# A change to a kernel

A Trainium2 kernel in raw Bass. Each change is traced through the code before it is run; then its result is given, and at the end why.

## The inputs

The reference program's inputs, by name, type and shape:

~~~text
x: float32 [1, 4096, 512]
ctx_1024: float32 [1, 3202, 512]
g_xattn: float32 [1]
g_ffn: float32 [1]
L0_xattn_w_sim: float32 [1536]
L0_xattn_b_sim: float32 [1]
L0_xattn_W_qv: float32 [2048, 512]
L0_xattn_b_qv: float32 [512]
L0_ffn_w_router: float32 [512, 8]
L0_ffn_b_router: float32 [8]
L0_ffn_w1: float32 [8, 512, 2048]
L0_ffn_b1: float32 [8, 2048]
L0_ffn_w2: float32 [8, 2048, 512]
L0_ffn_b2: float32 [8, 512]
~~~

## The kernel

This version passes the check below. Parts that the changes do not touch are left out, as marked.

~~~python
from contextlib import ExitStack
import concourse.bass as bass
from concourse import mybir
ALU = mybir.AluOpType
ACT = mybir.ActivationFunctionType
F32 = mybir.dt.float32
F16 = mybir.dt.float16
I32 = mybir.dt.int32
U32 = mybir.dt.uint32
AX = mybir.AxisListType
RMAX = bass.bass_isa.ReduceOp.max
P = 128
# ... lines 13 to 61 left out
    CH = 8
# ... lines 63 to 67 left out
        self.E, self.D, self.F = E, D, F = w1.shape
        self.KD, self.KF = D // P, F // P
        take, _ = cutter(arena[:, at:])
        self.w1s = take([2, self.KD * F], F16)
        self.w2s = None
        self.raw = take([self.KD * F], F32)
        self.b1n, self.b1T = take([P], F32), take([P], F32)
        self.mw, self.mw4, self.mb = take([1], F32), take([4], F32), take([1], F32)
        self.wp2, self.s1, self.s2, self.inv1, self.inv2, self.hb, self.hp2, self.sh = (
            take([1], F32) for _ in range(8))
        self.en, self.order = take([E], F32), take([E], U32)
        self.fullest, self.which, self.turn = take([8], F32), take([8], U32), take([E], F32)
# ... lines 80 to 99 left out
        D, F, KF = self.D, self.F, self.KF
# ... lines 101 to 115 left out
    def max_part(self, dve, u, c):
        dve.wait_ge(self.raw_loaded[c], 16 * (u + 1))
        n = self.KD * self.F // 4
        s = Steps(dve, self.mx_step, u, 5)
        s.n = c
        s.step(dve.tensor_reduce(self.mw4[:, c:c + 1], self.raw[:, c * n:(c + 1) * n], AX.X, ALU.max,
                                 apply_absolute_value=True))
        if c == 3:
            s.wait()
            s.step(dve.tensor_reduce(self.mw, self.mw4, AX.X, ALU.max))
# ... lines 126 to 154 left out
    def low_part(self, dve, u, c, second):
        n = self.KD * self.F // self.CH
        w, sc = self.split(second)
        dve.wait_ge(self.s_hi, self.CH * u + c + 1)
        dve.scalar_tensor_tensor(out=w[:, 1, c * n:(c + 1) * n], in0=self.raw[:, c * n:(c + 1) * n],
                                 scalar=sc[:, 0:1], in1=w[:, 0, c * n:(c + 1) * n], op0=ALU.mult,
                                 op1=ALU.subtract).then_inc(self.s_lo, 1)
class FirstHalf:
    def __init__(self, nc, st, ps, arena, ew, rows, spare):
        def sem(name):
            return st.enter_context(nc.semaphore(name))
        self.ew, self.rows = ew, rows
        self.CAP = CAP = rows.shape[0] // ew.E
        self.HALF = CAP // 2
        KD, KF = ew.KD, ew.KF
        take, off = cutter(arena[:, :EARLY])
        self.hT = take([KF, 2, CAP], F16)
# ... lines 172 to 176 left out
        self.h32 = [take([CAP], F32, spare + v * CAP) for v in range(2)]
        self.psA = [ps[:, n, 0:self.HALF] for n in (0, 1, 6, 7)]
        self.xt_loaded = [[sem(f"xt_loaded_{h}_{r}") for r in range(2)] for h in range(2)]
        self.done, self.g_done, self.hi, self.lo = (sem(n) for n in ("a_done", "a_gelu", "a_hi", "a_lo"))
    def turn_rows(self, sp, e, h):
        CAP, HALF, D = self.CAP, self.HALF, self.ew.D
# ... lines 183 to 186 left out
    def chunk(self, pe, f):
        ew, KD = self.ew, self.ew.KD
        if f == 0:
            pe.wait_ge(ew.s_lo, ew.CH)
        if f >= 4:
            pe.wait_ge(self.g_done, f - 3)
        for s, r in ((0, 0), (1, 0), (0, 1)):
            if f == 0 and s == 0:
                pe.wait_ge(self.xt_loaded[0][r], 16)
            for k in range(KD):
                mm = pe.matmul(self.psA[f % 4], ew.w1s[:, s, k * ew.F + f * P:k * ew.F + (f + 1) * P],
                               self.XT[:, r, k, 0:self.HALF],
                               start=(k + s + r == 0), stop=(k == KD - 1 and r == 1))
        mm.then_inc(self.done, 1)
    def gelu(self, act, f, e):
        ew, half = self.ew, slice(0, self.HALF)
# ... lines 203 to 219 stand in the diff
            return st.enter_context(nc.semaphore(name))
        self.w_qv, self.b_qv, self.g_x, self.g_f, self.w_r, self.b_r, self.hc = w_qv, b_qv, g_x, g_f, w_r, b_r, hc
        self.D = D = w_qv.shape[1]
        self.KD = KD = D // P
        self.FT = FT = 3 * KD
        E = w_r.shape[1]
        take, off = cutter(arena)
        self.Wt = take([FT, 2, D], F16)
# ... lines 228 to 232 left out
        self.scores = off[0]
# ... lines 234 to 257 left out
    def load_x(self, sp, x, b, v):
        sp.dma_start(self.x2[v], x[bass.ds(b * 256, 256), :].rearrange("(q p) d -> p q d", p=P))\
            .then_inc(self.x_loaded[v], 16)
# ... lines 261 to 266 left out
    def load_weights(self, eng, n):
        part = slice(n * self.KD, (n + 1) * self.KD)
        eng.dma_start(self.W[n], self.w_qv.rearrange("(c p) d -> p c d", p=P)[:, part, :])\
           .then_inc(self.w_loaded[n], 16)
# ... lines 271 to 355 left out
    def low(self, dve, n):
        k = self.ORDER[n]
        dve.wait_ge(self.w_hi, n + 1)
        dve.scalar_tensor_tensor(out=self.Wt[:, k, 1, :], in0=self.W[k // self.KD][:, k % self.KD, :],
                                 scalar=self.sc3[:, k // self.KD:k // self.KD + 1],
                                 in1=self.Wt[:, k, 0, :], op0=ALU.mult, op1=ALU.subtract).then_inc(self.w_lo, 1)
def attention(nc, st, ps, arena, cst, x, ctx, w_sim, b_sim, feats, rows, hc_out, mg):
    D = x.shape[1]
    KD = D // P
    NI, J = x.shape[0], ctx.shape[0]
    IB = 256
    NB = NI // IB
    QT = IB // P
    U = NI // P
    JT = -(-J // P)
    FT = mg.FT
    JR = J - (JT - 1) * P
    TC = 4
    CW = TC * P
    NC = -(-J // CW)
    TILES = [(TC * c, min(TC * c + TC, JT)) for c in range(NC)]
    COLS = [(CW * c, min(CW * c + CW, J)) for c in range(NC)]
    NPAIR = JT // 2
# ... lines 379 to 385 stand in the diff
    qT = take([QT, 2 * KD, P], F16)
    assert off[0] == mg.queries
    qh = take([QT, 2, D], F16)
    eh = take([QT, 2, D], F16)
    w23b = take([2, D], F32)
    w1b = take([D], F32)
    row0 = take([D], F32)
    assert off[0] == mg.scores
    S = take([2, J + -J % 4], F32)
# ... lines 395 to 399 left out
    PT = take([LAST, 2 * TC, P], F16)
# ... lines 401 to 410 left out
    ew, ewt = take([U], F32), take([QT], F32)
# ... lines 412 to 415 left out
    m, neg, R = take([2], F32), take([2], F32), take([2], F32)
    lt, tz, rw, new, npool, wt = take([1], F32), take([2], F32), take([2], F32), take([1], F32), take([1], F32), take([1], F32)
    zero, bs = take([1], F32), take([1], F32)
# ... lines 419 to 423 left out
    rowbuf = (row0, hq)
    psS = [ps[:, n, :] for n in range(4)]
    psO = [ps[:, 4 + n, :] for n in range(2)]
# ... lines 427 to 433 stand in the diff
        return st.enter_context(nc.semaphore(name))
    made, tail_zero, tail_loaded, setup, eye = (sem(s) for s in ("made", "tail_zero", "tail_loaded", "setup", "eye"))
    w23_loaded, w1_loaded = sem("w23_loaded"), sem("w1_loaded")
    ctx_loaded = [sem(f"ctx_loaded_{c}") for c in range(NC)]
    c_sum, n_done, g_step, common = (sem(s) for s in ("c_sum", "n_done", "g_step", "common"))
    v_step, v_done = sem("v_step"), sem("v_done")
    c_hi, c_lo, c_tail, ct_done = (sem(s) for s in ("c_hi", "c_lo", "c_tail", "ct_done"))
    ct_out = [sem(f"ct_out_{v}") for v in range(2)]
    ct_turned = {c: sem(f"ct_turned_{c}") for c in range(1, NC)}
# ... lines 443 to 445 left out
    row_step, row_hi, q0_done, q0_ready = (sem(s) for s in ("row_step", "row_high", "q0_done", "q0_ready"))
    q_turned = [sem(f"q_turned_{q}") for q in range(QT)]
    qk_done, scores_ready, max_done, m_step, exp_done, hi_done, p_ready, l_step, av_done = (
        sem(s) for s in ("qk_done", "scores_ready", "max_done", "m_step", "exp_done", "hi_done", "p_ready",
# ... lines 450 to 457 left out
    mg.f_lo, mg.f_all = f_lo, 2 * U
    LK, EK = 3 * QT + 1, QT + 1
    RK, MK, GK, HK = 3, 2, 4, 7
    COPIES = (0, 32, 64)
    AHEAD = 5
    UNIT0 = FIRST[0][LAST] + 1
# ... lines 464 to 467 left out
    def sync(sp):
        def load_x(b):
            if not isinstance(b, int) or b:
                sp.wait_ge(x_loaded, 16 * b)
                apart(sp, sp_passed)
            sp.dma_start(xs[:, bass.ds(b % XR, 1)].rearrange("p o q d -> p (o q) d"),
                         x[bass.ds(b * IB, IB), :].rearrange("(q p) d -> p q d", p=P)).then_inc(x_loaded, 16)
        def load_ctx(c):
            a, z = TILES[c]
            z = min(z, JT - 1)
            sp.dma_start(raw[:, a:z, :], ctx[a * P:z * P, :].rearrange("(j p) d -> p j d", p=P))\
                .then_inc(ctx_loaded[c], 16)
# ... lines 480 to 513 left out
        def load_early(n):
            if n == 0:
                for q in range(QT):
                    sp.wait_ge(q_turned[q], 16 * (NB - 1))
                sp.wait_ge(row_step, RK * U)
                sp.wait_ge(e_out, 16 * NB)
            mg.load_weights(sp, n)
# ... lines 521 to 531 stand in the diff
                    store_e(1)
                if c == 3 and loads:
                    if not first:
                        sp.wait_ge(acc_step, 2 * (u - 2))
                        apart(sp, sp_passed)
# ... lines 537 to 544 stand in the diff
                blank_rows(*piece)
            if last:
                load_second()
            for c in range(NC):
                if not last:
# ... lines 550 to 556 left out
        def load_first():
            for v in range(2):
                sp.wait_ge(f_out[v], 16 * (U // 2 - 1))
            mg.load_feats(sp, feats, 0, 0)
            mg.load_x(sp, x, 0, 0)
        def load_second():
            for v in range(2):
                sp.wait_ge(f_out[v], 16 * (U // 2))
            sp.wait_ge(p_ready, NC * U)
            mg.load_feats(sp, feats, 1, 1)
            mg.load_x(sp, x, 1, 1)
        for v in range(2):
            sp.sem_inc(f_out[v], 16)
        load_x(0)
        sp.dma_start(w23b, w_sim[D:3 * D].rearrange("(n d) -> n d", n=2).partition_broadcast(P))\
# ... lines 572 to 587 stand in the diff
        store_e(0)
        for c in range(NC):
# ... lines 590 to 599 left out
        body(NB, last=True, norms=False, loads=False)
        store_f(U - 1, 1)
        for v in range(2):
            sp.wait_ge(f_out[v], 16 * (U // 2 + 1))
# ... lines 604 to 618 left out
    def vector(dve):
        def norm_stats(b):
            s = Steps(dve, ln_step, b, LK)
            dve.wait_ge(x_loaded, 16 * b + 16)
            for q in range(QT):
                s.step(dve.bn_stats(stats[:, q, :], xrow(b, q)))
            s.wait()
            apart(dve, dve_passed)
            for q in range(QT):
                s.step(dve.bn_aggr(mv[:, q, :], stats[:, q, :]))
        def norm(b):
            s = Steps(dve, ln_step, b, LK)
            s.n = 2 * QT
            dve.wait_ge(ln_sd, b + 1)
            s.link(dve.reciprocal(rs, sd))
            for q in range(QT):
                s.step(dve.tensor_scalar(xrow(b, q), xrow(b, q), mv[:, q, 0:1], rs[:, q:q + 1],
                                         ALU.subtract, ALU.mult))
        def norm_lo(b):
            for q in range(QT):
                dve.wait_ge(ln_hi, QT * b + q + 1)
                dve.tensor_tensor(eh[:, q, 1, :], xrow(b, q), eh[:, q, 0, :], ALU.subtract).then_inc(ln_lo, 1)
# ... lines 641 to 655 left out
        def query_rows(u, b, q, row, at):
            s = Steps(dve, row_step, u, RK, at)
            if not isinstance(u, int) or u:
                s.wait()
            dve.wait_ge(ln_step, LK * (b + 1))
            s.link(dve.scalar_tensor_tensor(out=row, in0=xrow(b, q), scalar=qrow[:, 0:1], in1=w23b[:, 1, :],
                                            op0=ALU.mult, op1=ALU.mult))
            s.step(dve.scalar_tensor_tensor(out=row, in0=w23b[:, 0, :], scalar=qscale[:, 0:1], in1=row,
                                            op0=ALU.mult, op1=ALU.add))
        def query_lo(u, q, row):
            dve.wait_ge(row_hi, u + 1)
            dve.tensor_tensor(qh[:, q, 1, :], row, qh[:, q, 0, :], ALU.subtract).then_inc(row_step, 1)
# ... lines 668 to 677 left out
        def common_scale():
            s = Steps(dve, common, 0, 4)
            dve.wait_ge(g_step, GK * NC)
            s.link(dve.tensor_reduce(gmax, gp2, AX.X, ALU.max))
            s.link(dve.tensor_scalar(gms.bitcast(I32), gmax.bitcast(I32), -1, float((254 + TOP) << 23),
                                     ALU.mult, ALU.add))
            s.step(dve.tensor_scalar(pscale, gp2, gms[:, 0:1], P_SCALE * 2.0 ** -TOP, ALU.mult, ALU.mult))
            dve.wait_ge(c_sum, NC)
            s.step(dve.tensor_reduce(vmax, csum, AX.X, ALU.max))
# ... lines 687 to 695 left out
        def split_low(p):
            dve.wait_ge(c_hi, p + 1)
            dve.scalar_tensor_tensor(out=ctxN[:, 2 * p:2 * p + 2, 1, :], in0=raw[:, 2 * p:2 * p + 2, :],
                                     scalar=gscale[:, 2 * p // TC:2 * p // TC + 1],
                                     in1=ctxN[:, 2 * p:2 * p + 2, 0, :], op0=ALU.mult, op1=ALU.subtract)\
               .then_inc(c_lo, 1)
        def turned(j):
            dve.wait_ge(ct_done, j + 1)
            dve.tensor_copy(ctxT[:, :, j * P:(j + 1) * P], psT[j % 2]).then_inc(ct_out[j % 2], 1)
# ... lines 705 to 708 left out
        def chunk_max(n, par, c):
            dve.wait_ge(scores_ready, n + 1)
            dve.tensor_reduce(mxc[:, par, c:c + 1], slot(par, c), AX.X, ALU.max).then_inc(max_done, 1)
        def row_max(u, par, count):
            s = Steps(dve, m_step, u, MK)
            dve.wait_ge(max_done, count)
            s.link(dve.tensor_reduce(m[:, par:par + 1], mxc[:, par, :], AX.X, ALU.max))
            s.step(dve.tensor_scalar(neg[:, par:par + 1], m[:, par:par + 1], -1.0, None, ALU.mult))
# ... lines 717 to 762 left out
        def half(b, i, first=False, last=False, norms=True):
# ... lines 764 to 766 left out
            for c in range(NC):
# ... lines 768 to 791 left out
                if norms and not i:
# ... lines 793 to 796 left out
                    if c == 4:
                        norm_lo(b + 1)
                    if c == 5:
                        norm_weight(b + 1)
                if first and not i:
                    if c == 0:
                        norm_lo(1)
                    if c == 1:
                        norm_weight(1)
# ... lines 806 to 814 stand in the diff
            if not (last and i):
                row_sum(u - 1, old)
            if not last:
                row_max(u, par, NC * (u + 1))
# ... lines 819 to 826 left out
        def total_rows():
            dve.wait_ge(hc_done, 1)
            dve.tensor_copy(wtot, psH[:, KD:KD + 1]).then_inc(hc_all, 1)
            dve.tensor_copy(hc, psH[:, 0:KD]).then_inc(hc_all, 1)
# ... lines 831 to 843 left out
        s.link(dve.tensor_scalar(qp2.bitcast(I32), bound.bitcast(I32), EXPONENT, None, ALU.bitwise_and))
        s.link(dve.tensor_scalar(qscale.bitcast(I32), qp2.bitcast(I32), -1, float((254 + TOP) << 23),
# ... lines 846 to 913 stand in the diff
        pool_top(0, 0, 0)
        value_scale()
        pool_rows(0, 0, 0)
        row_sum(0, 0)
        half(1, 0, first=True)
        half(1, 1, first=True)
        with dve.Fori(2, NB - 1) as b:
            half(b, 0)
# ... lines 922 to 932 left out
    def scalar(act):
        def squares(c):
            a, z = TILES[c]
            act.wait_ge(ctx_loaded[c], 16)
            if c == LAST:
                act.wait_ge(tail_loaded, 16 * len(COPIES))
            if c:
                act.wait_ge(c_sum, c)
            act.activation(junk[:, 0:(z - a) * D], raw[:, a:z, :].rearrange("p j d -> p (j d)"), ACT.Square,
                           accum_out=csum[:, c:c + 1]).then_inc(c_sum, 1)
        def split_high(p):
            act.wait_ge(g_step, GK * (2 * p // TC) + 3)
            if p >= 2:
# ... lines 946 to 951 stand in the diff
                act.wait_ge(q_turned[q], 8 * (u - q) - 16)
            act.copy(qh[:, q, 0, :], row).then_inc(row_hi, 1)
        def norm_sd(b):
            act.wait_ge(ln_step, LK * b + 2 * QT)
            act.activation(sd, mv[:, :, 1], ACT.Sqrt, bias=lneps[:, 0:1], scale=1 / LN_SCALE ** 2)\
               .then_inc(ln_sd, 1)
        def norm_hi(b):
            if not isinstance(b, int) or b:
                act.wait_ge(e_out, 16 * b)
            for q in range(QT):
                act.wait_ge(ln_step, LK * b + 2 * QT + 2 + q)
                act.copy(eh[:, q, 0, :], xrow(b, q)).then_inc(ln_hi, 1)
        def scores(n, bank, par, c, freed=None):
            act.wait_ge(qk_done, n + 1)
            if freed is not None:
                act.wait_ge(p_ready, freed)
            w = COLS[c][1] - COLS[c][0]
            act.activation(slot(par, c), psS[bank][:, 0:w], ACT.Identity, bias=zero[:, 0:1],
                           scale=sinv[:, c:c + 1]).then_inc(scores_ready, 1)
# ... lines 971 to 997 left out
        def output_highs(u, q):
            for n, v in enumerate((hq, ehs)):
# ... lines 1000 to 1002 left out
                act.copy(feat[:, q, n, 0, :], v).then_inc(f_hi, 1)
        def half(b, i, first=False, last=False, norms=True):
            u = 2 * b + i
            par, old = i, 1 - i
            for c in range(NC):
# ... lines 1008 to 1015 left out
                if norms and not i:
                    if c == 3:
                        norm_sd(b + 1)
                    if c == 4:
# ... lines 1020 to 1026 stand in the diff
                if first and not i and c == 0:
                    norm_hi(1)
        def total_weight():
            act.wait_ge(hc_all, 2)
            act.activation(f, tz[:, 0:1], ACT.Exp, bias=ngt[:, 0:1]).then_inc(f_ready, 1)
# ... lines 1032 to 1082 stand in the diff
        query_high(3, 1, row0, RK * 3 + 2)
        probabilities(0, 0, 6)
        pool_weight(0)
        half(1, 0, first=True)
        half(1, 1, first=True)
        with act.Fori(2, NB - 1) as b:
            half(b, 0)
# ... lines 1090 to 1099 left out
    def tensor(pe):
        def sums(c):
            pe.wait_ge(c_sum, c + 1)
            if c >= 2:
                pe.wait_ge(g_step, GK * (c - 2) + 1)
            pe.matmul(psN[c % 2][:, c:c + 1], onesf, csum[:, c:c + 1], start=True, stop=True).then_inc(n_done, 1)
        def turn(j):
            pe.wait_ge(c_lo, j // 2 + 1)
            if j >= 2:
                pe.wait_ge(ct_out[j % 2], j // 2)
            for s in range(2):
                for k in range(KD):
                    mm = pe.transpose(psT[j % 2][:, s * KD + k, :], ctxN[:, j, s, k * P:(k + 1) * P], ident)
            mm.then_inc(ct_done, 1)
        def turn_query(q, out):
            pe.wait_ge(row_step, 2 * QT + q + 1)
            for s in range(2):
                for k in range(KD):
                    mm = pe.transpose(out[:, s * KD + k, :], qh[:, q, s, k * P:(k + 1) * P], ident)
# ... lines 1119 to 1126 stand in the diff
        def scores(bank, q, c):
            a, z = COLS[c]
            out = psS[bank][:, 0:z - a]
            for k in range(KD):
                for s, r in ((0, 0), (0, 1), (1, 0)):
                    mm = pe.matmul(out, qT[:, q, s * KD + k, :], ctxT[:, r * KD + k, a:z],
                                   start=(k == 0 and s + r == 0), stop=(k == KD - 1 and s == 1))
            mm.then_inc(qk_done, 1)
        def products(u, q, c, first=False):
# ... lines 1136 to 1139 left out
            for j in range(a, z):
                if j == JT - 1:
                    mm = pe.matmul(psO[q], PTl[:, 2, :], ctxN[:, j, 0, :], start=False, stop=True)
                    continue
                for s, r in ((0, 0), (0, 1), (1, 0)):
                    turned = PT[:, c, s * TC + j - a, :] if c < LAST else PTl[:, s, :]
                    mm = pe.matmul(psO[q], turned, ctxN[:, j, r, :], start=(j + s + r == 0), stop=False)
            mm.then_inc(av_done, 1)
        def half(b, i, first=False, last=False):
            u = 2 * b + i
            for c in range(NC):
                if not last:
                    if c == 0:
                        pe.wait_ge(q_turned[i], 16 * b)
                    pe.wait_ge(scores_ready, NC * u + c - 1)
                    scores(c % 4, i, c)
# ... lines 1156 to 1162 stand in the diff
                if last and i and c == 2:
                    pe.wait_ge(hc_all, 3)
                    for k in range(KD):
                        pe.matmul(psH[:, k:k + 1], acc[:, k * P:(k + 1) * P], f, start=True, stop=True)
                    pe.matmul(psH[:, KD:KD + 1], onesf, fw, start=True, stop=True).then_inc(hc_done, 1)
# ... lines 1168 to 1203 stand in the diff
        half(1, 0, first=True)
        half(1, 1, first=True)
        with pe.Fori(2, NB) as b:
            half(b, 0)
            half(b, 1)
        for i in range(2):
            half(NB, i, last=True)
        pe.wait_ge(scores_ready, NC * U)
        for q in range(QT):
            mg.merge(pe, q, psY_first)
        pe.wait_ge(acc_step, 2 * U)
    return sync, gpsimd, vector, scalar, tensor
def merge_and_route(nc, st, ps, arena, cst, x, feats, rows, x1_out, mg, ew, fh):
    D = x.shape[1]
    KD = D // P
    NI = x.shape[0]
    IB = 256
    NB, QT = NI // IB, IB // P
    E = ew.E
    CAP = rows.shape[0] // E
# ... lines 1224 to 1273 left out
    y_step, sd_done, hi_done, turned, xt_ready, logits, e_done, r_step, counted = (sem(s) for s in (
        "y_step", "sd_done", "row_hi", "turned", "xt_ready", "logits", "e_done", "r_step",
        "counted"))
# ... lines 1277 to 1285 left out
    RK = R1 + 20 + QT
# ... lines 1287 to 1356 left out
    def vector(dve):
# ... lines 1358 to 1445 left out
        def route_1_of(c):
            s = route_1(RK * c, slice(0, QT), c + 1)
            assert s.n == R1
        def route_2_of(c):
            s = Steps(dve, r_step, c, RK)
            s.n = R1
            s = route_2(s, slice(c * QT, (c + 1) * QT), slice(0, QT), c, c + 1, c + 1)
            assert s.n == RK, (s.n, RK)
# ... lines 1454 to 1478 left out
        dve.tensor_reduce(ew.mb, ew.b1n, AX.X, ALU.max, apply_absolute_value=True).then_inc(ew.init, 1)
        dve.wait_ge(ew.b1_turned, 1)
        dve.tensor_copy(ew.b1T, psB).then_inc(ew.init, 1)
        for b in range(1, NB - 1):
            body(b)
            for c in MAXES.get(b, ()):
                ew.max_part(dve, 0, c)
            for c in SPLITS.get(b, ()):
                ew.low_part(dve, 0, c, False)
            if b == SCALED:
                dve.wait_ge(ew.en_made, 1)
# ... lines 1490 to 1505 stand in the diff
            act.copy(xT[:, q].rearrange("p s k i -> p (s k) i"), psR[q]).then_inc(xt_ready, 1)
        def exp_of(c):
            act.wait_ge(r_step, RK * c + 3 + 2 * QT)
            act.activation(ex, lgx, ACT.Exp).then_inc(e_done, 1)
        def body(b):
# ... lines 1511 to 1521 left out
            for q in range(QT):
                act.activation(halves[r][:, q, 0:D], x2[v][:, q, :], ACT.Identity, bias=shift[:, q:q + 1],
                               scale=rs[:, q:q + 1]).then_inc(hi_done, 1)
# ... lines 1525 to 1540 left out
    def tensor(pe):
# ... lines 1542 to 1571 left out
        def counts(c):
            pe.wait_ge(r_step, RK * c + R1)
            pe.matmul(psK[:, 0:QT, :], tri, mask, start=True, stop=True)
            pe.matmul(psK[:, QT:2 * QT, :], ones, mask, start=True, stop=True).then_inc(counted, 1)
# ... lines 1576 to 1585 left out
            merge(b, v, 1, 0, 6, old)
            router(b - 1)
            merge(b, v, 1, 6, FT, old)
# ... lines 1589 to 1605 stand in the diff
            for i in range(NR):
                body(NR * m + 2 + i, i % 2, 2 * m + 1 + i // 2, (1 + i) % NR)
# ... lines 1608 to 1611 left out
def experts(nc, st, ps, arena, cst, ew, fh, b2, rows, out, sent, rows_sent):
    E, D, F, KD, KF, CH, SK = ew.E, ew.D, ew.F, ew.KD, ew.KF, ew.CH, ew.SK
    CAP = rows.shape[0] // E
    ST = CAP // P
    HALF = CAP // 2
# ... lines 1617 to 1619 left out
    hT, XT, h32, xt_loaded = fh.hT, fh.XT, fh.h32, fh.xt_loaded
# ... lines 1621 to 1625 left out
    w1s = ew.w1s
# ... lines 1627 to 1630 left out
    b1T, en, inv1, inv2, sh, s_step, s_lo = ew.b1T, ew.en, ew.inv1, ew.inv2, ew.sh, ew.s_step, ew.s_lo
    psH = ps[:, 0:4, 0:HALF].rearrange("p (v h) i -> p v h i", h=2)
    psO, psL = ps[:, 4:6, :], ps[:, 6:8, 0:D // 2]
    def sem(name):
        return st.enter_context(nc.semaphore(name))
    info_loaded, a_step, last_made = sem("info_loaded"), sem("a_step"), sem("last_made")
    h_done, g_done, h_hi, h_lo = (sem(s) for s in ("h_done", "g_done", "h_hi", "h_lo"))
    o_done, o_bias, o_scaled, added, b2_loaded = (sem(s) for s in (
        "o_done", "o_bias", "o_scaled", "added", "b2_loaded"))
# ... lines 1640 to 1646 stand in the diff
                .then_inc(info_loaded, 16)
        def load_b2(e):
            sp.dma_start(b2b, b2[bass.ds(e, 1), :].partition_broadcast(P).rearrange("p o d -> p (o d)"))\
# ... lines 1650 to 1656 left out
        with sp.Fori(0, E - 1) as n:
# ... lines 1658 to 1661 left out
            sp.wait_ge(s_lo, CH * (2 * n + 2))
# ... lines 1663 to 1697 left out
    def vector(dve):
        def weights_of(e):
# ... lines 1700 to 1703 left out
            s.link(dve.tensor_tensor(da, info[:, :, 1], info[:, :, 2], ALU.subtract))
            s.link(dve.tensor_tensor(da, da, eq, ALU.mult))
            s.link(dve.tensor_tensor(al[0], da, info[:, :, 2], ALU.add))
        def keep_weights(e):
            s = Steps(dve, a_step, e, AK)
            s.n = 5
            s.step(dve.tensor_copy(al[1], al[0]))
# ... lines 1711 to 1729 stand in the diff
                if f == 14:
                    dve.wait_ge(added, 16 * ST * e)
                    keep_weights(e)
                if f < 4:
                    ew.max_part(dve, 2 * e + 1, f)
# ... lines 1735 to 1738 left out
                dve.wait_ge(h_hi, n + 1)
                dve.scalar_tensor_tensor(out=hT[:, f, 1, :], in0=h32[f % 2], scalar=sh[:, 0:1],
                                         in1=hT[:, f, 0, :], op0=ALU.mult, op1=ALU.subtract).then_inc(h_lo, 1)
# ... lines 1742 to 1777 left out
    def scalar(act):
        def second_half():
            half = slice(HALF, CAP)
# ... lines 1781 to 1792 stand in the diff
            ex = ew.expert(act, e)
            for f in range(KF):
                n = e * KF + f
# ... lines 1796 to 1798 left out
                if f >= 2:
                    act.wait_ge(h_lo, n - 1)
                act.activation(h32[f % 2].rearrange("p (h i) -> p h i", h=2), psH[:, f % 2], ACT.Gelu,
                               bias=b1T[:, bass.ds(ex * KF + f, 1)], scale=inv1[:, 0:1]).then_inc(g_done, 1)
                act.wait_ge(g_done, n + 1)
                act.mul(hT[:, f, 0, :], h32[f % 2], sh[:, 0:1]).then_inc(h_hi, 1)
                if 5 <= f < 5 + CH:
                    ew.high_part(act, 2 * e + 1, f - 5, True)
        def layer_2(e, more=True):
            for t in range(ST if more else TL):
# ... lines 1809 to 1815 left out
                act.mul(oa[t % 2], o32[t % 2], al[1][:, t:t + 1]).then_inc(o_scaled, 1)
# ... lines 1817 to 1824 left out
        act.mul(o32[TL % 2], b2b, al[1][:, TL:TL + 1]).then_inc(last_made, 1)
    def tensor(pe):
# ... lines 1827 to 1840 stand in the diff
            pe.wait_ge(s_lo, CH * (2 * e + 1))
            for f in range(KF):
                n = e * KF + f
                if f >= 2:
                    pe.wait_ge(g_done, n - 1)
                for h in range(2):
                    for s, r in ((0, 0), (1, 0), (0, 1)):
                        if f == 0 and s == 0:
                            pe.wait_ge(xt_loaded[h][r], 16 * (e + 1))
                        for k in range(KD):
                            mm = pe.matmul(psH[:, f % 2, h, :], w1s[:, s, k * F + f * P:k * F + (f + 1) * P],
                                           XT[:, r, k, h * HALF:(h + 1) * HALF],
                                           start=(k + s + r == 0), stop=(k == KD - 1 and r == 1))
                mm.then_inc(h_done, 1)
        def layer_2(e, tiles):
            pe.wait_ge(s_lo, CH * (2 * e + 2))
# ... lines 1857 to 1888 left out
def gated_layer(nc, x, ctx, g_x, g_f, w_sim, b_sim, w_qv, b_qv, w_r, b_r, w1, b1, w2, b2, out):
    x, ctx, out = (a.rearrange("o n d -> (o n) d") for a in (x, ctx, out))
    NI, D = x.shape
    E = w_r.shape[1]
    CAP = max(1, int(1.25 * NI / E))
    ROW = D + 4
    with ExitStack() as st:
        def sbuf(name, shape, dtype):
            return st.enter_context(nc.sbuf_tensor(name, shape, dtype))[:]
        arena = sbuf("arena", [P, 52400], F32)
# ... lines 1899 to 1902 left out
        ps = st.enter_context(nc.psum_tensor("ps", [P, 8, 512], F32))
        feats = nc.dram_tensor("feats", [NI, 3, 2, D], F16, kind="Internal").ap()
        rows = nc.dram_tensor("rows", [E * CAP, ROW], F32, kind="Internal").ap()
        mg = MergeOperands(nc, st, arena, SMALL, NI // 256, w_qv, b_qv, g_x, g_f, w_r, b_r, hc)
        sp_1, pool_1, dve_1, act_1, pe_1 = attention(nc, st, ps, arena[:, :SMALL], cst, x, ctx, w_sim, b_sim, feats,
                                                    rows, hc, mg)
        ew = ExpertWeights(nc, st, arena, EARLY, w1, b1, w2)
        fh = FirstHalf(nc, st, ps, arena, ew, rows, mg.queries)
# ... lines 1911 to 1955 left out
~~~

## The check

Each version is built for the chip and then run in the instruction-level simulator with its race detector on. The run must end, and the outputs must be finite and agree with the reference within bounds. A version can fail by a data race, a semaphore race, a deadlock, NaN or inf, wrong values, a read of memory that it has not written, or a refusal by the build. The simulator fills memory that was never written with NaN and refuses most reads of bytes that still belong to an earlier tile.

## Change 1, to the kernel above

~~~diff
--- before.py
+++ after.py
@@ -203,17 +203,22 @@
         act.wait_ge(self.done, f + 1)
         if f == 0:
             act.wait_ge(ew.s_step, ew.SK)
-        if f >= 2:
-            act.wait_ge(self.lo, f - 1)
-        act.activation(self.h32[f % 2][:, half], self.psA[f % 4], ACT.Gelu, bias=ew.b1T[:, bass.ds(e * ew.KF + f, 1)],
-                       scale=ew.inv1[:, 0:1]).then_inc(self.g_done, 1)
-        act.wait_ge(self.g_done, f + 1)
-        act.mul(self.hT[:, f, 0, half], self.h32[f % 2][:, half], ew.sh[:, 0:1]).then_inc(self.hi, 1)
+        if f % 2 == 0 and f >= 4:
+            act.wait_ge(self.lo, f - 2)
+        buf = self.h32[f // 2 % 2]
+        act.activation(buf[:, f % 2 * self.HALF:(f % 2 + 1) * self.HALF], self.psA[f % 4], ACT.Gelu,
+                       bias=ew.b1T[:, bass.ds(e * ew.KF + f, 1)], scale=ew.inv1[:, 0:1]).then_inc(self.g_done, 1)
+        if f % 2:
+            act.wait_ge(self.g_done, f + 1)
+            act.mul(self.hT[:, f - 1:f + 1, 0, half], buf.rearrange("p (f i) -> p f i", f=2), ew.sh[:, 0:1])\
+               .then_inc(self.hi, 2)
     def low(self, dve, f):
         half = slice(0, self.HALF)
-        dve.wait_ge(self.hi, f + 1)
-        dve.scalar_tensor_tensor(out=self.hT[:, f, 1, half], in0=self.h32[f % 2][:, half], scalar=self.ew.sh[:, 0:1],
-                                 in1=self.hT[:, f, 0, half], op0=ALU.mult, op1=ALU.subtract).then_inc(self.lo, 1)
+        dve.wait_ge(self.hi, f + 2)
+        dve.scalar_tensor_tensor(out=self.hT[:, f:f + 2, 1, half],
+                                 in0=self.h32[f // 2 % 2].rearrange("p (f i) -> p f i", f=2),
+                                 scalar=self.ew.sh[:, 0:1], in1=self.hT[:, f:f + 2, 0, half], op0=ALU.mult,
+                                 op1=ALU.subtract).then_inc(self.lo, 2)
 class MergeOperands:
     def __init__(self, nc, st, arena, at, NB, w_qv, b_qv, g_x, g_f, w_r, b_r, hc):
         def sem(name):
@@ -379,7 +384,9 @@
     LAST = NC - 1
     XR = 4
     BLANKS = 3
-    FIRST = ((0, 1, 2, 3, 5, 7, 8), (4, 6, 9, 10, 11, 12, 13))
+    FIRST = ((1, 2, 4, 5, 8, 9, 10), (0, 3, 6, 7, 11, 12, 13))
+    MAXES0 = 11
+    PET = 6
     assert TILES[LAST][1] - TILES[LAST][0] == 2 and JT == 2 * NPAIR
     take, off = cutter(arena)
     ctxT = take([2 * KD, JT * P], F16)
@@ -427,7 +434,7 @@
     psN = [ps[:, 4 + n, 0:NC] for n in range(2)]
     psV = ps[:, 7, 0:P]
     psT = [ps[:, 6 + n, :].bitcast(F16).rearrange("p (k i) -> p k i", i=P) for n in range(2)]
-    psQ = ps[:, 3, :].bitcast(F16).rearrange("p (k i) -> p k i", i=P)
+    psQ = [ps[:, 3 - n, :].bitcast(F16).rearrange("p (k i) -> p k i", i=P) for n in range(2)]
     psY_first = ps[:, 2:4, :]
     psX, psH = ps[:, 0, 0:P], ps[:, 1, 0:KD + 1]
     def sem(name):
@@ -521,11 +528,14 @@
         def body(b, first=False, last=False, norms=True, loads=True, piece=None, early=False):
             u = 2 * b
             for c in range(NC):
+                if last and c == 0:
+                    sp.wait_ge(qk_done, NC * U)
+                    mg.load_weights(sp, 2)
                 turn_p(u - 1, c)
-                if last and c in (1, 2):
-                    if c == 1:
-                        sp.wait_ge(qk_done, NC * U)
-                    mg.load_weights(sp, c + 1)
+                if last and c == 1:
+                    mg.load_weights(sp, 3)
+                if last and c == 3:
+                    load_first()
                 if c == 1 and not first and not last:
                     turn_q(u + 1, 1)
                 if c == 2 and first:
@@ -537,8 +547,6 @@
                     load_x(b + 2)
                 if c == 4 and not first:
                     store_f(u - 3, 1)
-                if last and c == 4:
-                    load_first()
                 if c == 5 and norms:
                     store_e(b + 1)
             if piece is not None:
@@ -572,16 +580,15 @@
             .then_inc(w23_loaded, 16)
         load_ctx(0)
         load_ctx(1)
-        sp.dma_start(w1b, w_sim[0:D].partition_broadcast(P)).then_inc(w1_loaded, 16)
-        sp.dma_start(bs, b_sim.partition_broadcast(P)).then_inc(w1_loaded, 16)
-        load_ctx(2)
-        load_x(1)
-        for c in range(3, NC):
+        for c in range(2, NC):
             load_ctx(c)
         sp.wait_ge(tail_zero, 1)
         for r in COPIES:
             sp.dma_start(raw[r:r + JR, JT - 1, :], ctx[(JT - 1) * P:J, :]).then_inc(tail_loaded, 16)
-        for j in range(TC, JT):
+        load_x(1)
+        sp.dma_start(w1b, w_sim[0:D].partition_broadcast(P)).then_inc(w1_loaded, 16)
+        sp.dma_start(bs, b_sim.partition_broadcast(P)).then_inc(w1_loaded, 16)
+        for j in range(PET, JT):
             turn_ctx(j)
         load_x(2)
         turn_q(2, 0)
@@ -806,9 +813,9 @@
                 if norms and i and c in (0, 3):
                     query_rows(2 * b + 2 + c // 3, b + 1, c // 3, row0, 0)
                 if last and not i:
-                    if c == 4:
+                    if c == 5:
                         total_top()
-                    if c == 5:
+                    if c == LAST:
                         total_weight()
                     if c == 2:
                         mg.max_router(dve)
@@ -846,68 +853,69 @@
                                  ALU.mult, ALU.add))
         s.link(dve.tensor_scalar(qrow, qscale, 1 / LN_SCALE, None, ALU.mult))
         query_rows(0, 0, 0, rowbuf[0], 0)
+        norm_lo(0)
         query_rows(0, 0, 1, rowbuf[1], 2)
+        query_lo(0, 0, rowbuf[0])
         chunk_scale(0)
+        query_lo(1, 1, rowbuf[1])
+        chunk_scale(1)
         dve.wait_ge(made, 6)
         dve.tensor_copy(ident, identf).then_inc(eye, 1)
-        chunk_scale(1)
         split_low(0)
         split_low(1)
-        split_low(2)
         chunk_scale(2)
         turned(0)
+        split_low(2)
+        turned(1)
+        turned(2)
         split_low(3)
-        query_lo(0, 0, rowbuf[0])
-        turned(1)
+        turned(3)
+        dve.wait_ge(q0_done, 2)
+        dve.tensor_copy(qT[:, 1], psQ[1]).then_inc(q0_ready, 1)
         split_low(4)
-        turned(2)
         chunk_scale(3)
+        norm_stats(1)
         split_low(5)
-        turned(3)
         split_low(6)
+        turned(4)
+        chunk_scale(4)
+        norm(1)
         split_low(7)
-        chunk_scale(4)
-        query_lo(1, 1, rowbuf[1])
+        query_rows(2, 1, 0, row0, 0)
         split_low(8)
+        chunk_scale(5)
         split_low(9)
-        chunk_scale(5)
+        split_low(10)
         chunk_max(FIRST[0][0], 0, 0)
-        dve.wait_ge(q0_done, 2)
-        dve.tensor_copy(qT[:, 1], psT[0]).then_inc(q0_ready, 1)
-        split_low(10)
         split_low(11)
+        chunk_scale(6)
+        common_scale()
+        split_low(12)
         chunk_max(FIRST[0][1], 0, 1)
-        chunk_scale(6)
-        norm_stats(1)
-        chunk_max(FIRST[0][2], 0, 2)
-        split_low(12)
-        norm(1)
-        query_rows(2, 1, 0, row0, 0)
-        common_scale()
-        chunk_max(FIRST[0][3], 0, 3)
         query_lo(2, 0, row0)
         chunk_max(FIRST[1][0], 1, 0)
-        norm_lo(0)
-        chunk_max(FIRST[0][4], 0, 4)
         chunk_max(FIRST[1][1], 1, 1)
-        chunk_max(FIRST[0][5], 0, 5)
-        chunk_max(FIRST[0][6], 0, 6)
-        row_max(0, 0, UNIT0)
         dve.wait_ge(w1_loaded, 32)
         norm_weight(0)
         tail_low()
+        chunk_max(FIRST[0][2], 0, 2)
+        chunk_max(FIRST[0][3], 0, 3)
+        chunk_max(FIRST[1][2], 1, 2)
+        chunk_max(FIRST[1][3], 1, 3)
+        chunk_max(FIRST[0][4], 0, 4)
+        chunk_max(FIRST[0][5], 0, 5)
+        chunk_max(FIRST[0][6], 0, 6)
+        row_max(0, 0, MAXES0)
         low(0, 0, 0)
-        chunk_max(FIRST[1][2], 1, 2)
+        chunk_max(FIRST[1][4], 1, 4)
         low(0, 0, 1)
-        chunk_max(FIRST[1][3], 1, 3)
+        chunk_max(FIRST[1][5], 1, 5)
+        chunk_max(FIRST[1][6], 1, 6)
+        row_max(1, 1, 2 * NC)
         low(0, 0, 2)
-        chunk_max(FIRST[1][4], 1, 4)
         low(0, 0, 3)
         query_rows(3, 1, 1, row0, 0)
-        chunk_max(FIRST[1][5], 1, 5)
         low(0, 0, 4)
-        chunk_max(FIRST[1][6], 1, 6)
-        row_max(1, 1, 2 * NC)
         low(0, 0, 5)
         query_lo(3, 1, row0)
         low(0, 0, 6)
@@ -946,6 +954,9 @@
                 act.wait_ge(c_lo, p - 1)
             act.activation(ctxN[:, 2 * p:2 * p + 2, 0, :], raw[:, 2 * p:2 * p + 2, :], ACT.Identity,
                            bias=zero[:, 0:1], scale=gscale[:, 2 * p // TC:2 * p // TC + 1]).then_inc(c_hi, 1)
+        def turned(j):
+            act.wait_ge(ct_done, j + 1)
+            act.copy(ctxT[:, :, j * P:(j + 1) * P], psT[j % 2]).then_inc(ct_out[j % 2], 1)
         def query_high(u, q, row, ready):
             act.wait_ge(row_step, ready)
             if not isinstance(u, int) or u >= 4:
@@ -1020,7 +1031,7 @@
                         norm_hi(b + 1)
                 if norms and i and c in (1, 4):
                     query_high(2 * b + 2 + c // 3, c // 3, row0, RK * (2 * b + 2 + c // 3) + 2)
-                if last and not i and c == 5:
+                if last and not i and c == LAST:
                     total_weight()
                 if last and not i and c in (0, 1, 4, 5):
                     mg.sum_part(act, c if c < 2 else c - 2)
@@ -1032,51 +1043,52 @@
         act.wait_ge(made, 4)
         act.activation(warm, zero, ACT.Sqrt, bias=lneps[:, 0:1], scale=1.0)
         norm_sd(0)
+        norm_hi(0)
         squares(0)
         query_high(0, 0, rowbuf[0], 2)
         squares(1)
+        query_high(1, 1, rowbuf[1], 4)
+        squares(2)
         split_high(0)
-        squares(2)
         split_high(1)
+        act.wait_ge(q0_done, 1)
+        act.copy(qT[:, 0], psQ[0]).then_inc(q0_ready, 1)
         split_high(2)
         split_high(3)
         squares(3)
         split_high(4)
+        squares(4)
         split_high(5)
-        squares(4)
-        act.wait_ge(q0_done, 1)
-        act.copy(qT[:, 0], psQ).then_inc(q0_ready, 1)
         split_high(6)
+        squares(5)
+        turned(5)
+        norm_sd(1)
         split_high(7)
-        squares(5)
-        query_high(1, 1, rowbuf[1], 4)
-        scores(FIRST[0][0], 0, 0, 0)
         split_high(8)
+        squares(6)
+        scores(FIRST[1][0], 0, 1, 0)
+        scores(FIRST[0][0], 1, 0, 0)
         split_high(9)
-        squares(6)
-        scores(FIRST[0][1], 1, 0, 1)
         split_high(10)
+        query_high(2, 0, row0, RK * 2 + 2)
         split_high(11)
-        scores(FIRST[0][2], 2, 0, 2)
-        norm_sd(1)
-        scores(FIRST[0][3], 3, 0, 3)
+        scores(FIRST[0][1], 2, 0, 1)
+        scores(FIRST[1][1], 3, 1, 1)
+        scores(FIRST[0][2], 0, 0, 2)
+        scores(FIRST[0][3], 1, 0, 3)
         split_high(12)
-        scores(FIRST[1][0], 0, 1, 0)
-        query_high(2, 0, row0, RK * 2 + 2)
-        scores(FIRST[0][4], 1, 0, 4)
-        scores(FIRST[1][1], 2, 1, 1)
-        norm_hi(0)
-        scores(FIRST[0][5], 3, 0, 5)
-        scores(FIRST[0][6], 0, 0, 6)
-        scores(FIRST[1][2], 1, 1, 2)
+        scores(FIRST[1][2], 2, 1, 2)
+        scores(FIRST[1][3], 3, 1, 3)
+        scores(FIRST[0][4], 0, 0, 4)
+        scores(FIRST[0][5], 1, 0, 5)
+        scores(FIRST[0][6], 2, 0, 6)
         act.wait_ge(common, 4)
         probabilities(0, 0, 0)
+        scores(FIRST[1][4], 3, 1, 4)
         probabilities(0, 0, 1)
-        scores(FIRST[1][3], 2, 1, 3)
-        scores(FIRST[1][4], 3, 1, 4)
-        probabilities(0, 0, 2)
         scores(FIRST[1][5], 0, 1, 5)
         scores(FIRST[1][6], 1, 1, 6)
+        probabilities(0, 0, 2)
         probabilities(0, 0, 3)
         probabilities(0, 0, 4)
         probabilities(0, 0, 5)
@@ -1119,8 +1131,11 @@
             mm.then_inc(q0_done, 1)
         def first_scores(q, c):
             n = FIRST[q][c]
-            if c:
-                pe.wait_ge(ct_turned[c], 16 * (TILES[c][1] - TILES[c][0]))
+            a, z = TILES[c]
+            for v in range(2):
+                pe.wait_ge(ct_out[v], min(z, PET) // 2)
+            if z > PET:
+                pe.wait_ge(ct_turned[c], 16 * (z - max(a, PET)))
             if n >= 4:
                 pe.wait_ge(scores_ready, n - 3)
             scores(n % 4, q, c)
@@ -1156,7 +1171,7 @@
                 if first and not i and c == LAST:
                     pe.wait_ge(c_tail, 1)
                 products(u - 2, i, c, first)
-                if last and not i and c == 4:
+                if last and not i and c == 5:
                     pe.wait_ge(hc_step, HK * U)
                     pe.wait_ge(scores_ready, NC * U)
                     pe.matmul(psX, tz[:, 0:1].broadcast_to([P, P]), identf, start=True, stop=True).then_inc(top_done, 1)
@@ -1168,36 +1183,35 @@
         pe.wait_ge(made, 3)
         sums(0)
         sums(1)
+        pe.wait_ge(eye, 1)
+        turn_query(0, psQ[0])
         sums(2)
-        pe.wait_ge(eye, 1)
         turn(0)
         turn(1)
+        turn(2)
+        turn_query(1, psQ[1])
+        turn(3)
         sums(3)
-        turn(2)
-        turn_query(0, psQ)
-        turn(3)
-        sums(4)
-        pe.wait_ge(q0_ready, 1)
-        for v in range(2):
-            pe.wait_ge(ct_out[v], 2)
-        first_scores(0, 0)
-        first_scores(0, 1)
-        sums(5)
-        first_scores(0, 2)
-        turn_query(1, psT[0])
-        sums(6)
-        first_scores(0, 3)
+        turn(4)
+        turn(5)
         pe.wait_ge(q0_ready, QT)
         first_scores(1, 0)
-        first_scores(0, 4)
+        sums(4)
+        first_scores(0, 0)
+        sums(5)
+        first_scores(0, 1)
         first_scores(1, 1)
-        first_scores(0, 5)
-        first_scores(0, 6)
+        first_scores(0, 2)
+        first_scores(0, 3)
+        sums(6)
         first_scores(1, 2)
         first_scores(1, 3)
         pe.wait_ge(common, 4)
         pe.wait_ge(g_step, GK * NC)
         pe.matmul(psV, vmax.broadcast_to([P, P]), identf, start=True, stop=True).then_inc(v_done, 1)
+        first_scores(0, 4)
+        first_scores(0, 5)
+        first_scores(0, 6)
         first_scores(1, 4)
         first_scores(1, 5)
         first_scores(1, 6)
@@ -1490,16 +1504,14 @@
                 ew.scales(dve, 0, False)
         body(NB - 1)
         route_2_of(NB - 2)
-        for f in range(2):
+        fh.low(dve, 0)
+        route_1_of(NB - 1)
+        fh.low(dve, 2)
+        route_2_of(NB - 1)
+        for f in range(4, ew.KF, 2):
             fh.low(dve, f)
-        route_1_of(NB - 1)
-        for f in range(2, 4):
-            fh.low(dve, f)
-        route_2_of(NB - 1)
-        for f in range(4, ew.KF):
-            fh.low(dve, f)
-            if f in (10, 13):
-                ew.max_part(dve, 1, (f - 10) // 3)
+            if 6 <= f <= 12:
+                ew.max_part(dve, 1, (f - 6) // 2)
     def scalar(act):
         def copy_turned(c, q):
             act.wait_ge(turned, QT * c + q + 1)
@@ -1589,17 +1601,18 @@
         def last_chain():
             pe.wait_ge(y_step, YK * (NB - 2) + YQ[1])
             fh.chunk(pe, 0)
+            counts(NB - 2)
             fh.chunk(pe, 1)
             pe.wait_ge(y_step, YK * (NB - 1) + YQ[1])
+            fh.chunk(pe, 2)
             turn_rows(NB - 1, (NB - 1) % NR)
-            fh.chunk(pe, 2)
-            counts(NB - 2)
             fh.chunk(pe, 3)
+            fh.chunk(pe, 4)
             router(NB - 1)
-            for f in range(4, 6):
+            for f in range(5, 8):
                 fh.chunk(pe, f)
             counts(NB - 1)
-            for f in range(6, ew.KF):
+            for f in range(8, ew.KF):
                 fh.chunk(pe, f)
         body(1, 1, 0, 0, old=False)
         with pe.Fori(0, (NB - 4) // NR) as m:
@@ -1640,7 +1653,7 @@
     sp_passed = sem("sp_passed_3")
     AK = 7
     TL = ST - 1
-    HIGHS, LOWS = (4, 5, 7, 8, 10, 11, 13, 14), (5, 6, 8, 9, 11, 12, 14, 15)
+    HIGHS, LOWS = (1, 3, 4, 5, 7, 8, 9, 11), (2, 3, 5, 5, 7, 9, 9, 11)
     def sync(sp):
         def load_info(e):
             sp.dma_start(info, rows[bass.ds(e * CAP, CAP), D:D + 4].rearrange("(t p) c -> p t c", p=P))\
@@ -1711,19 +1724,20 @@
             s.step(dve.tensor_copy(tk[1], tk[0]))
         def second_half():
             half = slice(HALF, CAP)
-            for f in range(KF):
-                if f < 2:
-                    ew.max_part(dve, 1, f + 2)
-                if f == 3:
+            for f in range(1, KF, 2):
+                if f == 1:
                     ew.scales(dve, 1, True)
-                if f in LOWS:
-                    ew.low_part(dve, 1, LOWS.index(f), True)
+                for n in range(CH):
+                    if LOWS[n] in (f - 1, f):
+                        ew.low_part(dve, 1, n, True)
                 if f == 7:
                     weights_of(0)
                     keep_weights(0)
                 dve.wait_ge(h_hi, f + 1)
-                dve.scalar_tensor_tensor(out=hT[:, f, 1, half], in0=h32[f % 2][:, half], scalar=sh[:, 0:1],
-                                         in1=hT[:, f, 0, half], op0=ALU.mult, op1=ALU.subtract).then_inc(h_lo, 1)
+                dve.scalar_tensor_tensor(out=hT[:, f - 1:f + 1, 1, half],
+                                         in0=h32[f // 2 % 2].rearrange("p (f i) -> p f i", f=2), scalar=sh[:, 0:1],
+                                         in1=hT[:, f - 1:f + 1, 0, half], op0=ALU.mult, op1=ALU.subtract)\
+                   .then_inc(h_lo, 2)
         def layer_1(e):
             for f in range(KF):
                 n = e * KF + f
@@ -1781,12 +1795,17 @@
             e = ew.expert(act, 0)
             for f in range(KF):
                 act.wait_ge(h_done, f + 1)
-                if f >= 2:
-                    act.wait_ge(h_lo, f - 1)
-                act.activation(h32[f % 2][:, half], psH[:, f % 2, 1], ACT.Gelu,
+                if f in (0, 2):
+                    act.wait_ge(fh.lo, KF - 2 + f)
+                if f % 2 == 0 and f >= 4:
+                    act.wait_ge(h_lo, f - 2)
+                buf = h32[f // 2 % 2]
+                act.activation(buf[:, f % 2 * HALF:(f % 2 + 1) * HALF], psH[:, f % 2, f // 2 % 2], ACT.Gelu,
                                bias=b1T[:, bass.ds(e * KF + f, 1)], scale=inv1[:, 0:1]).then_inc(g_done, 1)
-                act.wait_ge(g_done, f + 1)
-                act.mul(hT[:, f, 0, half], h32[f % 2][:, half], sh[:, 0:1]).then_inc(h_hi, 1)
+                if f % 2:
+                    act.wait_ge(g_done, f + 1)
+                    act.mul(hT[:, f - 1:f + 1, 0, half], buf.rearrange("p (f i) -> p f i", f=2), sh[:, 0:1])\
+                       .then_inc(h_hi, 2)
                 if f in HIGHS:
                     ew.high_part(act, 1, HIGHS.index(f), True)
         def layer_1(e):
@@ -1827,14 +1846,14 @@
         def second_half():
             for f in range(KF):
                 if f < 2:
-                    pe.wait_ge(fh.g_done, KF - 2 + f)
-                if f >= 2:
-                    pe.wait_ge(g_done, f - 1)
+                    pe.wait_ge(fh.g_done, KF - 3 + f)
+                if f >= 4:
+                    pe.wait_ge(g_done, f - 3)
                 for s, r in ((0, 0), (1, 0), (0, 1)):
                     if f == 0 and s == 0:
                         pe.wait_ge(xt_loaded[1][r], 16)
                     for k in range(KD):
-                        mm = pe.matmul(psH[:, f % 2, 1, :], w1s[:, s, k * F + f * P:k * F + (f + 1) * P],
+                        mm = pe.matmul(psH[:, f % 2, f // 2 % 2, :], w1s[:, s, k * F + f * P:k * F + (f + 1) * P],
                                        XT[:, r, k, HALF:CAP], start=(k + s + r == 0), stop=(k == KD - 1 and r == 1))
                 mm.then_inc(h_done, 1)
         def layer_1(e):
~~~

### Trace

1. Hunks in order.
 - FirstHalf `gelu`/`low`: work in pairs on `h32[f // 2 % 2]`, `hi` and `lo` rise by 2.
 - Attention constants: new `FIRST`, `MAXES0 = 11`, `PET = 6`; `psQ` becomes banks 3 and 2.
 - SP: weight loads 2 and 3 earlier, `load_first` at c 3, setup loads reordered, `turn_ctx` from tile 6.
 - DVE, ACT, PE setup orders change; ACT gains `turned`; the total steps move one chunk later.
 - Route phase: `fh.low` by pairs, `max_part(dve, 1, ...)` at f 6, 8, 10, 12; PE `last_chain` reordered.
 - Experts: new `HIGHS`/`LOWS`, second half in pairs, PSUM banks `psH[:, f % 2, f // 2 % 2]`.

2. Pairing in FirstHalf. f=0 and f=1 fill the halves of `h32[0]`. At f=1 `wait_ge(self.g_done, 2)` precedes a mul over both chunks, `hi` = 2. `low(0)` waits `hi` 2 and gives `lo` 2. f=2,3 use `h32[1]`. f=4 returns to `h32[0]` and waits `lo` >= 2, exactly pair (0,1). f=14 uses `h32[1]` and waits 12, pair (10,11). Both views are [P, 2, HALF]. The buffers close.

3. Handing over to the second half. PE f=0 writes bank 0, f=1 bank 2, f=2 bank 1, f=3 bank 3. The old chunks 12 and 13 sit in banks 0 and 1; with KF = 16 the waits `KF - 3 + f` are 13 and 14, so gelu 12 precedes bank 0 and gelu 13 precedes bank 1. From f=4 the wait `g_done >= f - 3` frees the bank of f-4. ACT f=0 waits `fh.lo` 14 (pair 12,13 left `h32[0]`), f=2 waits 16 (pair 14,15 left `h32[1]`). Is bank 2 still being read? `xt_loaded[1]` at f=0 follows the loading of routed rows, so readers of routing PSUM are upstream of it; the exact owner of bank 2 there is left out.

4. Could HIGHS and LOWS lock ACT against DVE? DVE f=3 takes n=0,1, made by ACT after f=1 and f=3; ACT f=2,3 need no `h_lo`. DVE f=5 takes n=2,3, made at ACT f=4,5; ACT f=4 needs `h_lo` 2, given by DVE f=1. DVE f=7 needs ACT f=7, whose pair needs `h_lo` 4, given at DVE f=3. DVE f=9 needs ACT f=9 with `h_lo` 6, from f=5. DVE f=11 needs ACT f=11 with `h_lo` 8, from f=7. All eight n are covered in order. No cycle.

5. First scores. PE order is (1,0),(0,0),(0,1),(1,1),(0,2),(0,3),(1,2),(1,3),(0,4),(0,5),(0,6),(1,4),(1,5),(1,6), which gives n = 0..13 against `FIRST`. ACT reads banks 0,1,2,3,0,1,2,3,0,1,2, then 3,0,1: n % 4 each time. `MAXES0`: before `row_max(0, 0, MAXES0)` DVE issues n = 1,2,0,3,4,5,6,7,8,9,10, which is 11, and DVE is FIFO. `UNIT0` also becomes 11.

6. `ct_out` now has two producers: DVE does j 0-4, ACT does j 5. Can ACT's increment meet a wait meant for DVE's? `turned(5)` waits `ct_done` 6, which follows `turn(5)`, which waited `ct_out[1]` >= 2. So the third increment is ordered after the second. `first_scores` at c=0 waits 2, at c=1 waits 3 plus `ct_turned[1]` >= 32 for tiles 6 and 7. `psV` in bank 7 follows the c=1 wait, so ACT's read of `psT[1]` is finished.

7. `psQ[1]` in bank 2 and `psQ[0]` in bank 3: PE waits `q0_ready` QT before any score, so both copies precede n=2 and n=3. `row_step`: rows give 4, `query_lo` 5 and 6; the turns wait 5 and 6. `query_high(2, ...)` rewrites `qh[:, 0]` after ACT waited `q0_done` 1.

8. Setup deadlock walk.
 - DVE `norm_lo(0)` needs ACT `norm_hi(0)`, issued right after `norm_sd(0)`.
 - DVE `norm(1)` needs ACT `norm_sd(1)`, behind `turned(5)`; PE `turn(5)` needs `c_lo` 3 and `ct_out[1]` 2, both earlier.
 - `chunk_scale(4)` needs PE `sums(4)` behind `first_scores(1, 0)`, which needs only `ct_out` 2 and `q0_ready` 2.
 - `chunk_scale(6)` needs `sums(6)` behind n=5, which needs `scores_ready` 2 and tiles to 15, `c_lo` 8. ACT makes n=0 and n=1 before `split_high(9)`.
 - `split_low(12)` needs `split_high(12)` behind scores n=2..5, all free to run.
 - ACT `probabilities(0, 0, 0)` needs `row_max(0)`, whose scores ACT has already issued.
 Every wait is served.

9. `tail_low()` moves ahead of the maxima of the last chunk. The earlier place stood behind `chunk_max(FIRST[0][6])`, hence behind the transposes of tile JT-1. If `tail_low` writes `ctxN[:, JT-1, 0]`, does the DMA transpose still read it? The body of `tail_low` is left out; whether it waits on `ct_turned[LAST]` cannot be seen. The printed lines show no conflict.

10. `norm_hi(0)` now precedes the squares. Does `junk` overlay `eh`? The take of `junk` is left out. `query_high(0)` already wrote `qh`, the neighbour of `eh`, before later squares. Nothing printed joins the two.

11. SP last body: `load_first` waits `f_out[1]` >= 16·(U/2-1). Before `store_f(U-3, 1)` the stores up to U-5 number U/2-2, plus the initial 16: exactly the value. No hang. `load_weights(2)` waits `qk_done` NC·U, which depends on the previous body only.

12. Totals one chunk later: PE `psX` at c=5, DVE top at 5, weight at 6, ACT at 6; consistent, and bank 0 is guarded by `scores_ready` NC·U.

13. `last_chain`: chunk 4 needs gelu 0 before `router(NB - 1)`. DVE `low(0)` precedes `route_1_of(NB - 1)`, as lows 0 and 1 did, so gelus 0 and 1 come before its exponent in either order. Chunk 7 before `counts(NB - 1)` needs gelu 3, which needs no `lo`. `counts(NB - 2)` waits R1 of that block, beyond route 2 of the one before. Chunk 2 stays after the `y_step` wait. `max_part` covers c 0..3 before `scales(dve, 1, True)`.

14. The Trainium skill's overview says compute semaphores step by 1, yet here `hi`, `lo`, `h_hi` and `h_lo` step by 2. Every waiter takes the pair as a whole or a value reached later, so only a builder rule could object, and none is shown.

15. Forecast: counts, banks and order close. The riskiest new access is the rewrite of `h32` at second-half f=0, closed by `act.wait_ge(fh.lo, KF - 2 + f)`. The residual doubt is a data race at the moved `tail_low`, or at `junk` against `eh`, both on unprinted lines. A pass is the likelier result.

Verdict before the run: it passes the check (chance of passing: 69 in 100).

### Result

The version passed the check. It also gave the right result on a Trainium2 chip.

## Why change 1 passed

A near version failed with a data race:

~~~text
RaceCondition: Single-core race (core 0)
WRITE(arena) without proper synchronization with prior op READ(arena) which is DVE instruction #2187, but this WRITE is only synchronized with DVE instructions through #2185.
[cut]
~~~

From that version to this one:

~~~diff
--- before.py
+++ after.py
@@ -1796,4 +1796,6 @@
             for f in range(KF):
                 act.wait_ge(h_done, f + 1)
+                if f in (0, 2):
+                    act.wait_ge(fh.lo, KF - 2 + f)
                 if f % 2 == 0 and f >= 4:
                     act.wait_ge(h_lo, f - 2)
~~~

The place most easily broken is the handover of `h32` from `FirstHalf` to the second half. `fh.h32` is the same memory in both. With KF = 16 (inferred from the printed indices), pair (12,13) lies in `h32[0]` and pair (14,15) in `h32[1]`, and DVE reads them in the last two `fh.low` calls. ACT's second-half gelu writes `h32[0]` from f = 0 and `h32[1]` from f = 2.

The other printed waits do not cover those reads. PE's `pe.wait_ge(fh.g_done, KF - 3 + f)` counts gelus, not lows, and `h_lo` starts at f = 4. `act.wait_ge(fh.lo, KF - 2 + f)` asks 14 at f = 0 and 16 at f = 2. Each low adds 2, so these are the seventh and eighth lows: exactly the old readers.

The near version lacks only that wait and fails with a WRITE to `arena` against a DVE READ. The message names neither the writer nor the part of `arena`, but the added lines only hold ACT's second-half gelu until DVE's last lows have finished, so the pair is such a gelu and one of those lows. The older kernel needed no such wait: its `FirstHalf` used columns `slice(0, self.HALF)` of each `h32` buffer and its second half used `slice(HALF, CAP)`, so the two phases never touched the same bytes. The pairing fills whole buffers in both phases and so creates the overlap. The rule comes from the code and the message.

The trace in hindsight. The forecast was right. Step 3 decided it: it took the reads of the last two pairs and matched them to `fh.lo` 14 and 16, and step 15 named that wait as the riskiest point. The recounts of 11 maxima, of `ct_out` 2 and 3, and of U/2-1 increments of `f_out[1]` (U/2-2 stores and the initial one) agree with the printed code.

Steps 9 and 10 rested on left-out lines (`tail_low`, the take of `junk`), as did bank 2's earlier owner in step 3. The pass settles these for the simulator's run, without showing the protecting lines. It also settles step 14's doubt for this build: the increments of 2 were accepted, and the chip run gave the right result.

To carry over. When a change regroups a double buffer that a later phase reuses, recount, for the later phase's first write to each slot, which reader on another engine was last, and check for a wait that covers that read, here one on that reader's own semaphore at that count; a wait on an increment that the producer gave before that read, as PE's on `fh.g_done` here, does not cover it.
